# A change to a kernel

A Trainium2 kernel in raw Bass. Each change is traced through the code before it is run; then its result is given, and at the end why.

## The inputs

The reference program's inputs, by name, type and shape:

~~~text
x: float32 [8, 512, 256]
ctx_1024: float32 [8, 512, 256]
mask_BxS2_ff0: float32 [8, 512]
mask_Bx1xS_if1: int32 [8, 1, 512]
g_xattn: float32 [2]
g_ffn: float32 [2]
L0_xattn_Wq: float32 [256, 256]
L0_xattn_bq: float32 [256]
L0_xattn_Wk: float32 [256, 256]
L0_xattn_bk: float32 [256]
L0_xattn_Wv: float32 [256, 256]
L0_xattn_bv: float32 [256]
L0_xattn_Wp: float32 [256, 256]
L0_xattn_bp: float32 [256]
L0_ffn_gate_weight: float32 [32, 256]
L0_ffn_gate_up_proj: float32 [32, 384, 256]
L0_ffn_down_proj: float32 [32, 256, 192]
L1_xattn_Wq: float32 [256, 256]
L1_xattn_bq: float32 [256]
L1_xattn_Wk: float32 [256, 256]
L1_xattn_bk: float32 [256]
L1_xattn_Wv: float32 [256, 256]
L1_xattn_bv: float32 [256]
L1_xattn_Wo: float32 [256, 256]
L1_xattn_bo: float32 [256]
L1_ffn_wg: float32 [256, 8]
L1_ffn_w1: float32 [8, 256, 1024]
L1_ffn_b1: float32 [8, 1024]
L1_ffn_w2: float32 [8, 1024, 256]
L1_ffn_b2: float32 [8, 256]
~~~

## The kernel

This version passes the check below. Parts that the changes do not touch are left out, as marked.

~~~python
from contextlib import ExitStack
import concourse.bass as bass
from concourse import mybir
from concourse.alu_op_type import AluOpType as ALU
F32 = mybir.dt.float32
BF16 = mybir.dt.bfloat16
U32 = mybir.dt.uint32
I32 = mybir.dt.int32
ACT = mybir.ActivationFunctionType
AX = mybir.AxisListType
P = 128
B, S, D = 8, 512, 256
T = B * S
# ... lines 14 to 35 left out
def sb(c, ctx, name, shape, dt=F32):
    return ctx.enter_context(c.nc.sbuf_tensor(name, shape, dt))
class Semaphores:
# ... lines 39 to 45 left out
    def __exit__(self, *_):
# ... lines 47 to 50 left out
def wait(eng, sem, value):
    if isinstance(value, int) and value <= 0:
        return
    eng.wait_ge(sem, value)
# ... lines 55 to 69 left out
    c.before = sb(c, ctx, "before", [P, P], BF16)
# ... lines 71 to 127 left out
    pool.iota(ii[:, 200:200 + SPARE // P], pattern=[[P, SPARE // P]], base=T, channel_multiplier=1).then_inc(c.iota_s, 1)
    pool.iota(ii[:, 1:1 + NT], pattern=[[P, NT]], base=0, channel_multiplier=1)
    pool.iota(ii[:, 8:8 + E0], pattern=[[-CAP0, E0]], base=int(NOWHERE0), channel_multiplier=0)
    pool.iota(ii[:, 40:56].rearrange("p (k e) -> p k e", k=2), pattern=[[-SLOTS, 2], [-CAP1, E1]],
              base=int(NOWHERE1), channel_multiplier=0)
    pool.iota(ii[:, 256:256 + P], pattern=[[1, P]], base=0, channel_multiplier=0)
    pool.iota(ii[:, 512:512 + NT * (SLOTS // P)].rearrange("p (t h) -> p t h", t=NT), pattern=[[P, NT], [0, SLOTS // P]],
              base=0, channel_multiplier=0)
    pool.iota(ii[:, 384:385], pattern=[[1, 1]], base=1, channel_multiplier=1)
    pool.iota(ii[:, 400:400 + SLOTS // P].rearrange("p (e s) -> p e s", e=E0), pattern=[[0, E0], [P, CAP0 // P]],
              base=T + 1, channel_multiplier=1)
    pool.iota(ii[:, 56:64], pattern=[[1, E1]], base=0, channel_multiplier=0)
    n = CAP1 // P
    pool.iota(ii[:, 64:64 + E1 * n].rearrange("p (e s) -> p e s", e=E1),
              pattern=[[0, E1], [P, n]], base=0, channel_multiplier=1)
    pool.iota(ii[:, 128:128 + E1 * n].rearrange("p (e s) -> p e s", e=E1),
              pattern=[[CAP1, E1], [P, n]], base=0, channel_multiplier=1).then_inc(c.iota_s, 1)
    pool.wait_ge(c.tables, 1)
    for m in (c.ident, c.identb):
        pool.affine_select(out=m[:, :], in_=m[:, :], compare_op=ALU.not_equal, fill=1.0,
                           base=0, pattern=[[-1, P]], channel_multiplier=1)
    pool.affine_select(out=c.before[:, :], in_=c.before[:, :], compare_op=ALU.is_gt, fill=0.0,
                       base=0, pattern=[[1, P]], channel_multiplier=-1)
    pool.affine_select(out=c.hide_st[:, :], in_=c.hide_st[:, :], compare_op=ALU.is_ge, fill=HIDDEN,
                       base=0, pattern=[[1, P]], channel_multiplier=-1)
    pool.affine_select(out=c.hide_max[:, :], in_=c.hide_max[:, :], compare_op=ALU.is_ge, fill=HIDDEN,
                       base=0, pattern=[[-1, P]], channel_multiplier=1).then_inc(c.tables, 1)
    pool.wait_ge(c.tables, 2)
    pool.wait_ge(c.half_set, 1)
N_BANK = 2
# ... lines 158 to 176 stand in the diff
ONE_HOT_AT = (1, 4, 6, 7, 9, 10, 12, 14, 19, 20, 21, 22, 23, 24, 25, 26)
def whole_banks():
    return {u: ((u // NT, u % NT, 0),) for u in range(STEPS)}
def shared_banks():
    banks = {}
    for h in range(0, HEADS, 2):
        u = NT * h
        banks[u] = ((h, 0, 0), (h, 2, P))
        banks[u + 2] = ((h, 3, 0),)
        banks[u + 3] = ((h, 1, 0), (h + 1, 1, 2 * P))
        banks[u + 5] = ((h + 1, 0, 0), (h + 1, 2, P))
        banks[u + 7] = ((h + 1, 3, 0),)
    return banks
def score_banks(packed):
    banks = {}
    for g in range(GROUPS):
        if not packed:
            banks.update({16 * g + u: ((4 * g + u % 4, u // 4, 0),) for u in range(16)})
            continue
        for j, u in enumerate((0, 2, 3, 5)):
            banks[16 * g + u] = ((4 * g + j, 0, 0),)
        for j, u in enumerate((7, 8, 10, 11)):
            banks[16 * g + u] = ((4 * g + j, 3, 0), (4 * g + j, 1, P))
        for j, u in enumerate((13, 15)):
            banks[16 * g + u] = ((4 * g + 2 * j, 2, 0), (4 * g + 2 * j + 1, 2, 2 * P))
    return banks
class Layer:
    def __init__(self, c, ctx, layer):
        t_ = lambda name, shape, dt=F32: sb(c, ctx, f"{name}_{layer}", shape, dt)
        sem = lambda n: ctx.enter_context(c.nc.semaphore(f"{n}_{layer}"))
# ... lines 207 to 214 left out
        if layer:
            self.mask3 = t_("mask3", [P, B * S], BF16)
            self.maskc = t_("maskc", [P, B * NT])
# ... lines 218 to 226 left out
        self.w_in, self.b_in, self.l_in, self.stack_ones, self.w_ones, self.w_t, self.w_put, self.zeroed = (
            sem(n) for n in ("w_in", "b_in", "l_in", "stack_ones", "w_ones", "w_t", "w_put", "zeroed"))
# ... lines 229 to 244 left out
def attention(c, layer, a, x_in, ctx_in, mask, wq, bq, wk, bk, wv, bv, wp, bp, wroute, x_out, rows,
              qk_dram, mask_dram, tot0=None, token=None, slots=None, ffn=None):
    nc = c.nc
    causal = layer == 0
    E = E0 if layer == 0 else E1
    CAP = CAP0 if layer == 0 else CAP1
    W = W0 if layer == 0 else W1
    NSEL = 1 if layer == 0 else 2
# ... lines 253 to 257 left out
    ROW_SHIFT = STACK + 3 if causal else STACK
    ROWS = ROW_SHIFT + 3
    HALF = HEADS // 2
    MAX_BANKS = shared_banks() if causal else whole_banks()
    N_MAX = len(MAX_BANKS)
    MAX_NO = {u: i for i, u in enumerate(sorted(MAX_BANKS))}
    PACKED = causal
    SCORE_BANKS = score_banks(PACKED)
    N_SCORE = len(SCORE_BANKS)
    SCORE_NO = {u: i for i, u in enumerate(sorted(SCORE_BANKS))}
# ... lines 268 to 271 left out
    with ExitStack() as ctx:
        t_ = lambda name, shape, dt=F32: sb(c, ctx, f"{name}_{layer}", shape, dt)
        phase_sems = ctx.enter_context(Semaphores(nc))
        sem = lambda n: phase_sems(f"{n}_{layer}")
# ... lines 276 to 322 left out
        bank_ = lambda n: ctx.enter_context(nc.psum_tensor(f"{n}_{layer}", [P, 512], F32))
        work = [bank_(f"work{i}") for i in range(N_BANK)]
        mxb = [bank_(f"mxb{i}") for i in range(N_MX)]
        stb = [bank_(f"stb{i}") for i in range(N_ST)]
        ob = bank_("ob")
        if layer == 0:
            route_nat, bv3 = pt[0:E0, 0, 0:D], pt[:, 0, D:D + 3 * NC].rearrange("p (c r) -> p c r", c=NC)
            mrow = pt[0:B, 1, :]
            mparts = pt[0:B, 2:4, :].rearrange("p n s -> p (n s)").bitcast(BF16)[:, 0:3 * S].rearrange("p (r s) -> p r s", r=3)
            b_f = pt[0:3, 4, 0:D]
            b_h = [oT[0][0:3, :].bitcast(BF16)[:, r * D:(r + 1) * D] for r in range(3)]
            empty = pt[:, 5:10, :].rearrange("p n s -> p (n s)")[:, 0:SPARE // P * W1].rearrange("p (t w) -> p t w", w=W1)
            ii = on[:, :, :].rearrange("p t d -> p (t d)").bitcast(I32)
        names = ("x_in", "c_in", "res_in", "parts_out", "x_out", "scat0", "scat1", "shift_in0", "shift_in1",
                 "max_full", "max_free", "st_full", "st_free", "pt_free", "ob_evac",
                 "nchain", "stat_rdy", "pchain", "rstd_rdy", "xn_rdy", "hi_q", "hi_k", "rest_q", "rest_k", "mid_q", "mid_k",
                 "lo_q", "lo_k", "mchain0", "mchain1", "ochain", "nchain2", "stat2_rdy", "pchain2", "rstd2_rdy", "row_rdy",
                 "rchain", "lg_rdy", "ex_rdy", "sel_rdy", "idx_rdy", "mrdy", "gate_rdy", "row_out",
                 "hchain", "lo_rdy", "lchain", "blank_rdy", "blank_out", "place_rdy", "stored_in", "k_out", "ffn_in", "ichain")
        s = {n: sem(n) for n in names}
        full = {kind: sem(f"{kind}_full") for kind in PER_ITEM}
        evac = {kind: sem(f"{kind}_evac") for kind in PER_ITEM}
        stack_in = [[sem(f"stack_in{i}_{g}") for g in range(GROUPS)] for i in range(2)]
        N_STACK = 16 * (13 if causal else 12)
        block = ctx.enter_context(nc.Block(no_gpsimd_drain=True))
        ITERATIONS = range(-2, B + 2)
        FRONT = ("x", "q", "c", "k", "v")
        def item(it, k):
            return it + k if 0 <= it + k < B else None
        def bank_of(kind, t, b=None):
            if b == 0 and kind == "k":
                return stb[1 + t]
# ... lines 355 to 360 stand in the diff
            return kt * P if causal else 0
        def k_to(qt):
            return (qt + 1) * P if causal else S
        def quad(b, u):
            return (STEPS * b + u) // 4
        def slot(b, u):
            if PACKED:
                return SCORE_NO[u] % (N_SCORE // GROUPS)
            return quad(b, u) % (PT_SLOTS // 4) * 4 + u % 4
        def weights_of(b, g, kt, j):
            if not PACKED:
                return pt[:, slot(b, 16 * g + 4 * kt + j), q_from(kt):S]
            at, first = {0: (0, j), 1: (P, 4 + j), 2: (2 * P * (j % 2), 8 + j // 2), 3: (0, 4 + j)}[kt]
            return pt[:, first, at:at + S - q_from(kt)]
        @block.sync
        def _(sp):
            def load_x(n):
                wait(sp, s["xn_rdy"], n)
                sp.dma_start(xin[:, :, :], x_in[rows_of(n), :].rearrange("(t p) d -> p t d", p=P)).then_inc(s["x_in"], 16)
            def load_ctx(n):
                wait(sp, full["c"], 2 * n)
                sp.dma_start(crow[:, :, :], ctx_in[rows_of(n), :].rearrange("(t p) d -> p t d", p=P)).then_inc(s["c_in"], 16)
            def load_residual(b):
                wait(sp, s["x_out"], 16 * b)
                wait(sp, s["row_rdy"], b)
                sp.dma_start(xres[:, :, :], x_in[rows_of(b), :].rearrange("(t p) d -> p t d", p=P)).then_inc(s["res_in"], 16)
            def first_store():
                for side, ready, stored in ((1, s["lo_k"], s["k_out"]), (0, s["lo_q"], s["parts_out"])):
                    sp.wait_ge(ready, 1)
                    sp.dma_start(qk_dram[0][side].rearrange("r (c p) s -> p (r c) s", p=P),
# ... lines 391 to 398 left out
            def stack(n, g):
# ... lines 400 to 408 left out
                if causal:
                    sp.dma_start(kst[par][ROW_MASK:ROW_MASK + 3, 4 * g:4 * g + 4, :],
                                 mask_dram[:, n:n + 1, :].to_broadcast([3, 4, S])).then_inc(stack_in[par][g], 16)
            def shift(n, hf):
                sp.wait_ge(evac["shift"], 2 * n + hf + 1)
                for r in range(3):
                    sp.dma_start(qst[n % 2][ROW_SHIFT + r:ROW_SHIFT + r + 1, HALF * hf:HALF * hf + HALF, :],
                                 m3T[hf][HALF * r:HALF * (r + 1), :]).then_inc(s[f"shift_in{hf}"], 16)
# ... lines 417 to 421 left out
                sp.wait_ge(s["gate_rdy"], b + 1)
                sp.dma_start(rows[rows_of(b), :].rearrange("(t p) w -> p t w", p=P), rowb[0][:, :, :]).then_inc(s["row_out"], 16)
            load_x(0)
            load_ctx(0)
            if layer == 0:
                sp.dma_start(wk_s[:, :, :], wk.rearrange("(c p) n -> p c n", p=P)).then_inc(a.b_in, 16)
                for b_, s_ in ((bk, bk_s), (bq, bq_s)):
                    sp.dma_start(s_[:, :], b_.rearrange("(c p) -> p c", p=P), allow_slow_non_contiguous=True).then_inc(a.b_in, 16)
                for w, s_ in ((wq, wq_s), (wv, wv_s)):
                    sp.dma_start(s_[:, :, :], w.rearrange("(c p) n -> p c n", p=P)).then_inc(a.w_in, 16)
                sp.dma_start(mrow, mask).then_inc(a.l_in, 16)
                sp.dma_start(wp_s[:, :, :], wp.rearrange("(c p) n -> p c n", p=P)).then_inc(a.l_in, 16)
                sp.dma_start(bv_s[:, :], bv.rearrange("(c p) -> p c", p=P), allow_slow_non_contiguous=True).then_inc(a.l_in, 16)
                sp.dma_start(b_f, bp.partition_broadcast(3)).then_inc(a.l_in, 16)
                sp.dma_start(route_nat, wroute).then_inc(a.l_in, 16)
                sp.wait_ge(a.stack_ones, 1)
                ones = m3T[0][0:3, :].unsqueeze(1).to_broadcast([3, HEADS, S])
                sp.dma_start(kst[0][ROW_SHIFT:ROW_SHIFT + 3, :, :], ones).then_inc(a.w_ones, 16)
                sp.dma_start(qst[0][ROW_MASK:ROW_MASK + 3, :, :], ones).then_inc(a.w_ones, 16)
            load_ctx(1)
            load_x(1)
            if layer == 0:
                sp.wait_ge(a.m_rdy, 6)
                sp.dma_start(mask_dram.rearrange("r b s -> b r s"), mparts).then_inc(a.m_out, 16)
                sp.wait_ge(s["blank_rdy"], 1)
                sp.dma_start(slots.rearrange("(p h) o -> p (h o)", p=P), stored[:, :]).then_inc(s["blank_out"], 16)
            first_store()
            if layer == 0:
                sp.wait_ge(a.m_out, 16)
# ... lines 451 to 456 stand in the diff
                empty_store(c, sp, empty)
            load_residual(0)
            for it in ITERATIONS:
                prev, cur, nxt, nn, n3 = (item(it, k) for k in range(-1, 4))
# ... lines 461 to 482 stand in the diff
                if ffn and cur == B - 1:
                    sp.wait_ge(s["st_full"], N_SCORE * (B - 1))
                    for src, dst in zip(ffn, (a.w1, a.w2, a.b1, a.b2)):
                        sp.dma_start(dst, src, allow_slow_non_contiguous=True).then_inc(s["ffn_in"], 16)
                if layer == 0 and prev is not None:
                    store_rows(prev)
                if layer == 0 and cur == 0:
                    sp.wait_ge(c.empty_out, 16)
                if layer == 0 and cur is not None:
                    for dst in c.spares[cur::B]:
                        sp.dma_start(dst, c.blank[0:dst.shape[0], 0:dst.shape[1]]).then_inc(c.empty0, 16)
            if ffn:
                sp.wait_ge(s["ffn_in"], 64)
            if layer == 0:
                for par in range(2):
                    sp.wait_ge(s[f"scat{par}"], 16 * NSCAT * (LISTED // 2))
                sp.dma_start(stored[:, :], slots.rearrange("(p h) o -> p (h o)", p=P)).then_inc(s["stored_in"], 16)
                sp.wait_ge(s["stored_in"], 16)
            sp.wait_ge(s["x_out"], 16 * B)
            if layer == 0:
                sp.wait_ge(c.empty_out, 16)
                sp.wait_ge(a.w_ones1, 32)
                sp.wait_ge(s["row_out"], 16 * B)
                sp.wait_ge(c.empty0, 16 * len(c.spares))
        @block.tensor
        def _(pe):
            held = [None] * N_BANK
            def bank_free(kind, b, t):
                if kind == "k" and b == 0:
                    return
                bank = t if kind in ("q", "v") and b == 0 else BANK[kind, t]
                if held[bank]:
                    before, value = held[bank]
                    pe.wait_ge(evac[before], value)
                held[bank] = (kind, PER_ITEM[kind] * (b - LISTED if kind == "list" else b) + t + 1)
            def trip(kind, b, t, part):
# ... lines 519 to 574 left out
                    for i in range(NT):
                        for ci in range(NC):
                            done = pe.matmul(out[:, i * E:(i + 1) * E], yT[:, ci, i * P:(i + 1) * P], wr_s[:, ci, :],
                                             start=ci == 0, stop=ci == NC - 1)
                elif kind == "rank":
                    pe.wait_ge(s["sel_rdy"], b + 1)
                    for k in range(NSEL):
                        for i in range(NT + 1):
                            o = (k * (NT + 1) + i) * E
                            if i < NT:
                                done = pe.matmul(out[:, o:o + E], c.before[:, :], sel[:, k, i, :], start=True, stop=i == 0)
                            for ii in range(i):
                                done = pe.matmul(out[:, o:o + E], c.onesb[:, :], sel[:, k, ii, :],
                                                 start=i == NT and ii == 0, stop=ii == i - 1)
                elif kind == "list":
                    pe.wait_ge(s["lo_rdy"], 4 * (b - LISTED) + part + 1)
                    for k in range(8):
                        done = pe.matmul(out[:, N_HI * part:N_HI * (part + 1)], lo1[part % 2][:, k, :], hv[part % 2][:, k, :],
                                         start=k == 0, stop=k == 7)
                else:
                    pe.wait_ge(s["mrdy"], 2 * b + t + 1)
                    for qt in range(NT):
                        done = pe.matmul(out[0:3 * HALF, qt * P:(qt + 1) * P],
                                         m3[t][:, qt, :, :].rearrange("p r h -> p (r h)"), c.identb[:, :], start=True, stop=True)
                if part == 1 or kind not in TWO_PARTS:
                    done.then_inc(full[kind], 1)
            def maxima(n, u):
                par = n % 2
                rows_used = STACK + 3 if causal else STACK
                if u % 16 == 0:
# ... lines 605 to 618 stand in the diff
                        last = pe.matmul(out[:, nk - P:nk], c.identb[:, :], c.hide_max[:, :], start=False, stop=True)
                last.then_inc(s["max_full"], 1)
            def scores(b, u):
                par = b % 2
                if u % 32 == 0:
                    pe.wait_ge(s[f"shift_in{u // 32}"], 48 * (b + 1))
# ... lines 625 to 630 stand in the diff
                    to = at if PACKED else q_from(kt)
                    last = pe.matmul(bank[:, to:to + S - q_from(kt)], kst[par][0:ROWS, h, kt * P:(kt + 1) * P],
                                     qst[par][0:ROWS, h, q_from(kt):S], start=True, stop=not causal)
                    if causal:
                        last = pe.matmul(bank[:, to:to + P], c.identb[:, :], c.hide_st[:, :], start=False, stop=True)
                last.then_inc(s["st_full"], 1)
            def values(b, g, call):
                at = sorted(VALUE_CALLS)[call]
                if g == 0 and call == 0:
                    pe.wait_ge(evac["v"], 2 * b + 2)
                scored = sum(u < 16 * (g + 1) and u // 16 == g and {kt for _, kt, _ in SCORE_BANKS[u]} <= USED[at] for u in SCORE_BANKS)
                pe.wait_ge(s["st_free"], N_SCORE * b + N_SCORE // GROUPS * g + scored)
                if call == 0:
                    wait(pe, s["ob_evac"], 4 * b + g)
                for kt in VALUE_CALLS[at]:
                    for j in range(4):
                        last = pe.matmul(ob[32 * j:32 * j + 32, q_from(kt):S], va[b % 3][:, kt, 4 * g + j, :],
                                         weights_of(b, g, kt, j), start=kt == 0, stop=kt == VALUE_CALLS[max(VALUE_CALLS)][-1],
                                         tile_position=(0, 32 * j))
                last.then_inc(s["pt_free"], 1)
            def first():
                for kind in ("c", "k", "x", "q", "v"):
                    for t in range(2):
                        for part in range(2 if kind in TWO_PARTS else 1):
                            trip(kind, 0, t, part)
            def set_up():
                pe.wait_ge(a.l_in, 80)
                for cc in range(NC):
                    last = pe.transpose(stb[0][:, cc * E0:(cc + 1) * E0], route_nat[:, cc * P:(cc + 1) * P], c.ident[0:E0, 0:E0])
                last.then_inc(a.w_t, 1)
                pe.wait_ge(a.bv_rdy, 2)
                for ci in range(NC):
                    last = pe.matmul(ob[0:3, 0:D], bv3[:, ci, :], wp_s[:, ci, :], start=ci == 0, stop=ci == NC - 1)
                last.then_inc(a.bv_out, 1)
            if layer == 0:
                pe.wait_ge(c.tables, 2)
            first()
            if layer == 0:
                set_up()
            for it in ITERATIONS:
                prev, cur, nxt = (item(it, k) for k in range(-1, 2))
                if it == 0:
                    pe.wait_ge(a.va_ones, 1)
                    if layer == 0:
                        pe.wait_ge(c.made, 1)
                        pe.wait_ge(a.b_chain, N_SPLIT + 2)
# ... lines 677 to 686 stand in the diff
                        if u >= at and (u - at) % 16 == 0 and cur is not None:
                            values(cur, (u - at) // 16, call)
                    if u in TRIPS:
                        kind, k, t, part, _ = TRIPS[u]
                        if item(it, k) is not None and (kind != "list" or layer == 0 and item(it, k) >= LISTED) and (kind not in FRONT or item(it, k) > 0):
                            trip(kind, item(it, k), t, part)
        @block.scalar
        def _(act):
            def exps(b, u):
                if u not in SCORE_BANKS:
                    return
                no = N_SCORE * b + SCORE_NO[u]
                if PACKED and u % 16 in (0, 7):
                    wait(act, s["pt_free"], N_CALL * b + u // 16 * 2 - (1 if u % 16 == 0 else 0))
                if not PACKED and u % 4 == 0:
                    last = quad(b, u) - PT_SLOTS // 4
                    wait(act, s["pt_free"], last // (4 // len(VALUE_CALLS)) + 1)
                act.wait_ge(s["st_full"], no + 1)
                q0 = 0 if PACKED else q_from(SCORE_BANKS[u][0][1])
                act.activation(pt[:, slot(b, u), q0:S], stb[no % N_ST][:, q0:S], ACT.Exp, scale=SCALE).then_inc(s["st_free"], 1)
            def outputs(b, g):
                act.wait_ge(s["pt_free"], N_CALL * b + len(VALUE_CALLS) * (g + 1))
                wait(act, full["o"], 4 * b + g - 1)
                act.activation(oT[g % 2][:, :], ob[:, :], ACT.Copy).then_inc(s["ob_evac"], 1)
            def evacuate(kind, b, t):
                src = bank_of(kind, t, b)
                act.wait_ge(full[kind], 2 * b + t + 1)
                if kind == "x":
                    wait(act, full["q"], 2 * b)
# ... lines 716 to 774 left out
            def shift_out(n, hf):
                act.wait_ge(full["shift"], 2 * n + hf + 1)
# ... lines 777 to 780 left out
                act.activation(m3T[hf][:, :], bank_of("shift", hf)[0:3 * HALF, :], ACT.Copy).then_inc(evac["shift"], 1)
            def route(b):
                act.wait_ge(s["lg_rdy"], b + 1)
                act.activation(ex[:, :, :], lgs[:, :, :], ACT.Exp).then_inc(s["ex_rdy"], 1)
            if layer == 0:
                constants_scalar(c, act)
            evacuate("c", 0, 0)
            evacuate("c", 0, 1)
            for i in range(NT):
                norm1_apply(0, i)
            evacuate("x", 0, 0)
            evacuate("x", 0, 1)
            if layer == 0:
                act.wait_ge(a.b_in, 48)
            evacuate("k", 0, 0)
            evacuate("k", 0, 1)
            evacuate("q", 0, 0)
            evacuate("q", 0, 1)
            middle(0, 1)
            middle(0, 0)
            evacuate("v", 0, 0)
            evacuate("v", 0, 1)
            for it in ITERATIONS:
                prev, cur, nxt, nn, n3 = (item(it, k) for k in range(-1, 4))
                nn = nn or None
                if layer == 0 and it == 0:
                    act.wait_ge(c.empty_out, 16)
                    act.wait_ge(a.m_out, 16)
                    act.wait_ge(a.b_chain, N_SPLIT + 2)
                for u in range(STEPS):
                    if cur is not None:
                        exps(cur, u)
                    if u == 3 and nn is not None:
# ... lines 814 to 822 stand in the diff
                    if u in (33, 34, 35, 36) and prev is not None:
                        norm2_apply(prev, u - 33)
                    if u == 3 and prev is not None:
                        outputs(prev, 3)
                    if u in (19, 35, 51) and cur is not None:
                        outputs(cur, u // 16 - 1)
                    if u == 47 and prev is not None:
                        route(prev)
                    if u in TRIPS:
                        kind, k, t, part, _ = TRIPS[u]
                        ours = kind in ("x", "c", "n", "y") or kind in ("q", "k", "v") and part == 1
                        if ours and item(it, k) is not None and (kind not in FRONT or item(it, k) > 0):
                            evacuate(kind, item(it, k), t)
        @block.vector
        def _(dve):
            def norm1_stats(n, i):
                if i == 0:
                    dve.wait_ge(s["x_in"], 16 * (n + 1))
                dve.bn_stats(st6[:, i, :], xin[:, i, :]).then_inc(s["nchain"], 1)
            def norm1_mean(n):
                dve.wait_ge(s["nchain"], (NT + 1) * n + NT)
                for i in range(NT):
                    last = dve.bn_aggr(mv[:, i, :], st6[:, i, :])
                last.then_inc(s["nchain"], 1)
# ... lines 847 to 855 stand in the diff
                                             AX.X, ALU.max, negate=True)
                else:
                    for h, qt, at in MAX_BANKS[u]:
                        last = dve.tensor_reduce(nmx[:, qt, h:h + 1], got[:, at:at + k_to(qt)], AX.X, ALU.max, negate=True)
                last.then_inc(s["max_free"], 1)
            def shift_part(n, hf, r):
                heads = slice(HALF * hf, HALF * hf + HALF)
                link, at = s[f"mchain{hf}"], 4 * n + 2 * r
                if r == 0:
                    dve.wait_ge(s["max_free"], N_MAX * n + N_MAX // 2 * (hf + 1))
                    wait(dve, full["shift"], 2 * n + hf - 1)
                else:
                    dve.wait_ge(link, at)
                cast = dve.tensor_copy(m3[hf][:, :, r, :], nmx[:, :, heads])
                if r == 2:
                    cast.then_inc(s["mrdy"], 1)
                else:
                    cast.then_inc(link, 1)
                    dve.wait_ge(link, at + 1)
                    dve.tensor_tensor(nmx[:, :, heads], nmx[:, :, heads], m3[hf][:, :, r, :], ALU.subtract).then_inc(link, 1)
            def normalise(b, g):
                src = bank_of("o", g)[:, :].rearrange("p (t j c) -> p t j c", t=NT, j=4)
                dve.wait_ge(full["o"], 4 * b + g + 1)
                dve.reciprocal(rec4[:, :, :], src[:, :, :, DH]).then_inc(s["ochain"], 1)
                if g == 0:
                    wait(dve, full["n"], 2 * b)
                dve.wait_ge(s["ochain"], 4 * b + g + 1)
                dve.tensor_tensor(on[:, :, 4 * DH * g:4 * DH * (g + 1)].rearrange("p t (j d) -> p t j d", j=4), src[:, :, :, 0:DH],
                                  rec4[:, :, :].unsqueeze(3).to_broadcast([P, NT, 4, DH]), ALU.mult).then_inc(evac["o"], 1)
            def add_residual(b, t):
# ... lines 886 to 901 left out
            def route(b, link):
                lg = bank_of("lg", 0)[:, 0:NT * E].rearrange("p (t e) -> p t e", t=NT)
                got = bank_of("rank", 0)[:, 0:NSEL * (NT + 1) * E].rearrange("p (k t e) -> p k t e", k=NSEL, t=NT + 1)
# ... lines 905 to 953 left out
                elif link == 9:
                    dve.wait_ge(full["rank"], b + 1)
                    for k in range(NSEL):
                        last = dve.tensor_tensor(pos[:, k, :, :], got[:, k, 0:NT, :],
                                                 base[:, k, :].unsqueeze(1).to_broadcast([P, NT, E]), ALU.add)
                elif link == 10:
                    dve.tensor_tensor(base[:, :, :], got[:, :, NT, :], base[:, :, :], ALU.add).then_inc(evac["rank"], 1)
# ... lines 961 to 1016 left out
            def enlist(b):
                got = bank_of("list", 0)[:, 0:NT * N_HI].rearrange("p (t h) -> p t h", t=NT)
# ... lines 1019 to 1021 left out
                dve.tensor_scalar(part_[:, :, :], got, 0.0, float(S * b), ALU.is_gt, ALU.mult)
                dve.tensor_tensor(listed[:, :, :], got, listed[:, :, :], ALU.add).then_inc(evac["list"], 1)
# ... lines 1024 to 1045 left out
                        dve.tensor_tensor(mrow, mrow, mparts[:, r, :], ALU.subtract).then_inc(a.m_rdy, 1)
                dve.memset(bp3[:, :], 0.0)
                dve.memset(base[:, :, :], 0.0)
                dve.memset(stored[:, :], 0.0).then_inc(s["blank_rdy"], 1)
                dve.memset(listed[:, :, :], 0.0).then_inc(a.zeroed, 1)
            def set_up_bias():
                dve.wait_ge(a.w_t, 1)
                dve.tensor_copy(wr_s[:, :, :], stb[0][:, 0:NC * E0].rearrange("p (c e) -> p c e", c=NC)).then_inc(a.w_put, 1)
                dve.tensor_scalar(b_f, b_f, c.gates[0:3, 0:1], None, ALU.mult).then_inc(a.b_chain, 1)
                dve.wait_ge(a.bv_out, 1)
                dve.wait_ge(a.b_chain, 1)
                dve.tensor_tensor(b_f, b_f, ob[0:3, 0:D], ALU.add).then_inc(a.b_chain, 1)
                dve.wait_ge(a.zeroed, 1)
                dve.wait_ge(a.b_chain, 2)
                for link in range(N_SPLIT):
                    split_bias(c, dve, a, bp3, b_f, b_h, link, 2)
            if layer == 0:
                dve.memset(c.mhalf[:, :], -0.5).then_inc(c.half_set, 1)
                dve.memset(m3T[0][:, :], 1.0).then_inc(a.stack_ones, 1)
            else:
                dve.memset(base[:, :, :], 0.0).then_inc(a.zeroed, 1)
            for i in range(NT):
                norm1_stats(0, i)
            norm1_mean(0)
            if layer == 0:
                constants_vector(c, dve, ii, empty)
                set_up()
            split_first()
            for it in ITERATIONS:
                done, prev, cur, nxt, nn, n3 = (item(it, k) for k in range(-2, 4))
# ... lines 1076 to 1094 stand in the diff
                        norm1_stats(n3, u - 9)
                    if u == 13 and n3 is not None:
                        norm1_mean(n3)
                    if u in (17, 22) and prev is not None:
                        add_residual(prev, (17, 22).index(u))
                    if u in (23, 24, 26, 27) and prev is not None:
                        norm2_stats(prev, (23, 24, 26, 27).index(u))
                    if u == 28 and cur is not None:
# ... lines 1103 to 1112 stand in the diff
                        route(prev, u - 45)
                    if 48 <= u < 54 and prev is not None:
                        route(prev, u - 46)
                    if u == 53 and prev is not None:
                        route(prev, 8)
                    if u == 54 and prev is not None:
                        route(prev, 9)
                        route(prev, 10)
                    if u == 55 and cur is not None:
                        normalise(cur, 2)
                    if 56 <= u < 45 + N_LINK and prev is not None:
                        route(prev, u - 45)
            if token is not None:
                dve.wait_ge(s["lchain"], B - LISTED)
                dve.scalar_tensor_tensor(out=part_[:, :, :], in0=listed[:, :, :], scalar=0.0, in1=c.tile_no[:, :].rearrange("p (t h) -> p t h", t=NT),
                                         op0=ALU.is_gt, op1=ALU.mult).then_inc(s["lchain"], 1)
                dve.wait_ge(s["lchain"], B - LISTED + 1)
                dve.tensor_tensor(listed[:, :, :], listed[:, :, :], part_[:, :, :], ALU.add).then_inc(s["lchain"], 1)
                dve.wait_ge(s["lchain"], B - LISTED + 2)
                dve.tensor_reduce(found[:, :], listed[:, :, :].rearrange("p t h -> p h t"), AX.X, ALU.add).then_inc(s["lchain"], 1)
                dve.wait_ge(s["lchain"], B - LISTED + 3)
                dve.wait_ge(s["stored_in"], 16)
                dve.tensor_tensor(found[:, :], found[:, :], stored[:, :], ALU.add).then_inc(s["lchain"], 1)
                dve.wait_ge(s["lchain"], B - LISTED + 4)
                dve.scalar_tensor_tensor(out=missing[:, :], in0=found[:, :], scalar=0.0, in1=c.spare1[:, :],
                                         op0=ALU.is_equal, op1=ALU.mult).then_inc(s["lchain"], 1)
                dve.wait_ge(s["lchain"], B - LISTED + 5)
                dve.scalar_tensor_tensor(out=token[:, :], in0=found[:, :], scalar=-1.0, in1=missing[:, :],
                                         op0=ALU.add, op1=ALU.add).then_inc(s["lchain"], 1)
            if tot0 is not None:
                dve.wait_ge(evac["rank"], B)
# ... lines 1144 to 1153 left out
        def _(pool):
# ... lines 1155 to 1204 left out
            for it in ITERATIONS:
                done, prev, nn, n3 = item(it, -2), item(it, -1), item(it, 2), item(it, 3)
                nn = nn or None
                for u in range(STEPS):
# ... lines 1209 to 1218 left out
                    if u == 14 and n3 is not None:
                        norm1(n3)
# ... lines 1221 to 1226 left out
                    if u == 61 and n3 is not None:
                        rest(n3, 0)
            if layer:
                for par in range(2):
                    pool.wait_ge(s[f"scat{par}"], 16 * NSCAT * (B // 2))
def experts0(c, table, gate_up, down, x, token, a, mask, wq, bq, wk, bk, wv, bv, wp, bp, wroute):
# ... lines 1233 to 1237 left out
    with ExitStack() as ctx:
# ... lines 1239 to 1256 left out
        bank = [ctx.enter_context(nc.psum_tensor(f"e0_bank{i}", [P, 512], F32)) for i in range(7)]
        x_b, gu_b, dn_b, g_b, u_b, y_b = bank[0], bank[1:3], bank[3], bank[4], bank[5], bank[6]
# ... lines 1259 to 1264 left out
        mcol_i, mcol = t_("mcol_i", [B * NT, P], I32), t_("mcol", [B * NT, P])
        block = ctx.enter_context(nc.Block(no_gpsimd_drain=True))
        @block.sync
        def _(sp):
# ... lines 1269 to 1290 left out
        def _(pe):
            def set_up(e):
                m = e - 4
                wait(pe, a.w_put, m)
# ... lines 1295 to 1300 left out
                elif m == 4:
                    pe.wait_ge(a.m_t, 2)
                    pe.transpose(put_b[:, 0:B * NT], mcol[:, :], c.ident[0:B * NT, 0:B * NT]).then_inc(a.w_t, 1)
# ... lines 1304 to 1360 left out
        def _(act):
# ... lines 1362 to 1377 left out
        def _(dve):
# ... lines 1379 to 1397 left out
            def set_up(e):
# ... lines 1399 to 1414 left out
                elif e < 7:
                    dve.wait_ge(a.w_t, e - 3)
                    dve.tensor_copy((a.wq, a.wk, a.wv)[e - 4][:, :, :], put_b[:, :].rearrange("p (c n) -> p c n", c=NC)).then_inc(a.w_put, 1)
                elif e == 7:
                    dve.wait_ge(a.w_t, 4)
                    dve.tensor_scalar(a.wp[:, :, :], put_b[:, :].rearrange("p (c n) -> p c n", c=NC), c.gates[:, 1:2], None, ALU.mult).then_inc(a.w_put, 1)
                elif e == 8:
                    dve.wait_ge(a.w_t, 5)
                    dve.tensor_copy(a.maskc[:, :], put_b[:, 0:B * NT]).then_inc(a.w_put, 1)
                    dve.wait_ge(a.w_put, 4)
# ... lines 1425 to 1451 left out
        def _(pool):
# ... lines 1453 to 1474 left out
def experts1(c, a, rows, w1, w2, x, out):
# ... lines 1476 to 1478 left out
    with ExitStack() as ctx:
# ... lines 1480 to 1501 left out
        at = lambda per, b, extra=0: count(per, b[0], b[1], extra)
        block = ctx.enter_context(nc.Block())
        @block.sync
        def _(sp):
# ... lines 1506 to 1522 left out
        def _(pe):
# ... lines 1524 to 1573 left out
        def _(act):
# ... lines 1575 to 1600 left out
        def _(dve):
# ... lines 1602 to 1661 left out
        def _(pool):
# ... lines 1663 to 1698 left out
def program(nc, a, out):
    with ExitStack() as ctx:
# ... lines 1701 to 1708 left out
        mask_dram = dram("mask_parts", (3, B, S), BF16)
# ... lines 1710 to 1729 left out
def kernel(**inputs):
# ... lines 1731 to 1739 left out
    out = nc.dram_tensor("out_x", (B, S, D), F32, kind="ExternalOutput").ap()
# ... lines 1741 to 1743 left out
~~~

## The check

Each version is built for the chip and then run in the instruction-level simulator with its race detector on. The run must end, and the outputs must be finite and agree with the reference within bounds. A version can fail by a data race, a semaphore race, a deadlock, NaN or inf, wrong values, a read of memory that it has not written, or a refusal by the build. The simulator fills memory that was never written with NaN and refuses most reads of bytes that still belong to an earlier tile.

## Change 1, to the kernel above

~~~diff
--- before.py
+++ after.py
@@ -158,19 +158,18 @@
 N_MX, N_ST = 2, 3
 TRIPS = {
     0: ("c", 2, 0, 0, 0), 1: ("c", 2, 1, 0, 1),
-    3: ("k", 2, 0, 0, 0), 4: ("k", 2, 0, 1, 0), 17: ("shift", 0, 1, 0, 1),
+    3: ("k", 2, 0, 0, 0), 4: ("k", 2, 0, 1, 0), 5: ("shift", 0, 1, 0, 1),
     18: ("list", -2, 0, 0, 0), 20: ("list", -2, 0, 1, 0), 25: ("list", -2, 0, 2, 0), 28: ("list", -2, 0, 3, 0),
     8: ("o", -1, 3, 0, 1), 9: ("k", 2, 1, 0, 0), 11: ("n", -1, 0, 0, 1), 12: ("k", 2, 1, 1, 0), 13: ("n", -1, 1, 0, 1),
     15: ("p", -1, 0, 0, 0), 16: ("p", -1, 0, 1, 0), 19: ("p", -1, 1, 0, 1), 21: ("p", -1, 1, 1, 1),
     24: ("x", 3, 0, 0, 1), 27: ("o", 0, 0, 0, 1), 31: ("x", 3, 1, 0, 0), 32: ("v", 2, 0, 0, 1), 35: ("v", 2, 0, 1, 1),
-    49: ("shift", 1, 0, 0, 0), 39: ("o", 0, 1, 0, 0), 40: ("y", -1, 0, 0, 1), 41: ("y", -1, 1, 0, 0),
+    36: ("shift", 1, 0, 0, 0), 39: ("o", 0, 1, 0, 0), 40: ("y", -1, 0, 0, 1), 41: ("y", -1, 1, 0, 0),
     43: ("v", 2, 1, 0, 1), 45: ("lg", -1, 0, 0, 0), 47: ("v", 2, 1, 1, 1), 51: ("q", 3, 0, 0, 1), 52: ("rank", -1, 0, 0, 0),
     53: ("q", 3, 0, 1, 1), 55: ("o", 0, 2, 0, 0), 56: ("q", 3, 1, 0, 1), 60: ("q", 3, 1, 1, 1)}
 PER_ITEM = {"x": 2, "q": 2, "c": 2, "k": 2, "v": 2, "o": 4, "n": 2, "p": 2, "y": 2, "lg": 1, "rank": 1, "shift": 2, "list": 1}
 TWO_PARTS = ("q", "k", "v", "p")
 BANK = {(kind, t): bank for kind, _, t, _, bank in TRIPS.values()}
 STEPS = 64
-BEHIND = 15
 N_HI = SLOTS // P
 LISTED = 6
 SCATTER_AT = {6: (0, 4), 23: (4, 8), 30: (8, 20), 43: (20, 32)}
@@ -355,6 +354,13 @@
             if b == 0 and kind in ("q", "v"):
                 return work[t]
             return work[BANK[kind, t]]
+        EARLY = sum(u < 64 for u in MAX_BANKS)
+        def max_bank(n, u):
+            i = MAX_NO[u]
+            if n == 0 and i < EARLY:
+                ring = (*mxb, *stb)
+                return ring[i % len(ring)], i - len(ring) + 1
+            return mxb[i % N_MX], N_MAX * n + i - N_MX + 1
         def rows_of(b):
             return slice(b * S, (b + 1) * S)
         def q_from(kt):
@@ -451,6 +457,8 @@
                 sp.wait_ge(a.w_ones, 32)
             for g in range(GROUPS):
                 stack(0, g)
+                if g == 0:
+                    load_x(2)
             if layer == 0:
                 sp.dma_start(kst[1][ROW_SHIFT:ROW_SHIFT + 3, :, :], ones).then_inc(a.w_ones1, 16)
                 sp.dma_start(qst[1][ROW_MASK:ROW_MASK + 3, :, :], ones).then_inc(a.w_ones1, 16)
@@ -461,22 +469,24 @@
                 nn = nn or None
                 if nxt:
                     stack(nxt, 3)
+                if cur is not None:
+                    shift(cur, 1)
                 if nn is not None and nn + 1 < B:
                     load_ctx(nn + 1)
-                if cur is not None:
-                    shift(cur, 1)
-                if n3 is not None and n3 + 1 < B:
+                if n3 is not None and 2 < n3 + 1 < B:
                     load_x(n3 + 1)
                 if nn is not None:
                     parts_store(nn)
                     stack(nn, 0)
+                if nxt == 0:
+                    shift(nxt, 0)
                 if prev is not None:
                     store(prev)
                 if nn is not None:
                     stack(nn, 1)
                 if prev is not None and cur is not None:
                     load_residual(cur)
-                if nxt is not None:
+                if nxt:
                     shift(nxt, 0)
                 if nn is not None:
                     stack(nn, 2)
@@ -605,14 +615,16 @@
                     pe.wait_ge(stack_in[par][u // 16], N_STACK * (n // 2 + 1))
                     if n == 0 and u == 0:
                         pe.wait_ge(a.w_ones, 32)
+                        if causal:
+                            pe.wait_ge(a.w_put, 1)
                     if causal and n == 1 and u == 0:
                         pe.wait_ge(a.w_ones1, 32)
                 if u not in MAX_BANKS:
                     return
-                no = N_MAX * n + MAX_NO[u]
-                wait(pe, s["max_free"], no - N_MX + 1)
+                bank, freed = max_bank(n, u)
+                wait(pe, s["max_free"], freed)
                 for h, qt, at in MAX_BANKS[u]:
-                    out, nk = mxb[no % N_MX][:, at:at + k_to(qt)], k_to(qt)
+                    out, nk = bank[:, at:at + k_to(qt)], k_to(qt)
                     last = pe.matmul(out, qst[par][0:rows_used, h, qt * P:(qt + 1) * P], kst[par][0:rows_used, h, 0:nk],
                                      start=True, stop=not causal)
                     if causal:
@@ -625,6 +637,8 @@
                 if u not in SCORE_BANKS:
                     return
                 no = N_SCORE * b + SCORE_NO[u]
+                if no == 0:
+                    pe.wait_ge(s["max_free"], EARLY)
                 wait(pe, s["st_free"], no - N_ST + 1)
                 bank = stb[no % N_ST]
                 for h, kt, at in SCORE_BANKS[u]:
@@ -677,10 +691,8 @@
                 for u in range(STEPS):
                     if cur is not None:
                         scores(cur, u)
-                    if u < BEHIND and cur is not None:
-                        maxima(cur, u + STEPS - BEHIND)
-                    if u >= BEHIND and nxt is not None:
-                        maxima(nxt, u - BEHIND)
+                    if nxt is not None:
+                        maxima(nxt, u)
                     for call, at in enumerate(sorted(VALUE_CALLS)):
                         if u == at - 16 and prev is not None:
                             values(prev, GROUPS - 1, call)
@@ -814,9 +826,9 @@
                         middle(nn, 0)
                     if u == 21 and nn is not None:
                         middle(nn, 1)
-                    if u == 18 and cur is not None:
+                    if u == 6 and cur is not None:
                         shift_out(cur, 1)
-                    if u == 50 and nxt is not None:
+                    if u == 37 and nxt is not None:
                         shift_out(nxt, 0)
                     if u in (16, 17, 18, 20) and n3 is not None:
                         norm1_apply(n3, (16, 17, 18, 20).index(u))
@@ -847,9 +859,8 @@
                 dve.wait_ge(s["nchain"], (NT + 1) * (n + 1))
                 dve.tensor_scalar(minus1[:, :], mv[:, :, 0], -1.0, None, ALU.mult).then_inc(s["stat_rdy"], 1)
             def maxima(n, u):
-                no = N_MAX * n + MAX_NO[u]
-                got = mxb[no % N_MX]
-                dve.wait_ge(s["max_full"], no + 1)
+                got, _ = max_bank(n, u)
+                dve.wait_ge(s["max_full"], N_MAX * n + MAX_NO[u] + 1)
                 (h, qt, _), *others = MAX_BANKS[u]
                 if others and others[0][1] == qt:
                     last = dve.tensor_reduce(nmx[:, qt, h:h + 2], got[:, 0:2 * k_to(qt)].rearrange("p (h k) -> p h k", h=2),
@@ -1076,19 +1087,15 @@
                 for u in range(STEPS):
                     if layer == 0 and it == -2 and u == 14:
                         set_up_bias()
-                    if u < BEHIND and cur is not None and u + STEPS - BEHIND in MAX_BANKS:
-                        maxima(cur, u + STEPS - BEHIND)
-                    if u >= BEHIND and nxt is not None and u - BEHIND in MAX_BANKS:
-                        maxima(nxt, u - BEHIND)
+                    if nxt is not None and u in MAX_BANKS:
+                        maxima(nxt, u)
                     if layer == 0 and done is not None and done >= LISTED:
                         if u in ONE_HOT_AT:
                             one_hot(done, ONE_HOT_AT.index(u) // 4, ONE_HOT_AT.index(u) % 4)
                         if u == 29:
                             enlist(done)
-                    if u in (15, 16) and cur is not None:
-                        shift_part(cur, 1, u - 15)
-                    if u == 16 and cur is not None:
-                        shift_part(cur, 1, 2)
+                    if u < 3 and cur is not None:
+                        shift_part(cur, 1, u)
                     if u == 8 and prev is not None:
                         normalise(prev, 3)
                     if u in (9, 10, 11, 12) and n3 is not None:
@@ -1103,10 +1110,8 @@
                         normalise(cur, 0)
                     if u == 29 and prev is not None:
                         norm2_mean(prev)
-                    if u in (47, 48) and nxt is not None:
-                        shift_part(nxt, 0, u - 47)
-                    if u == 48 and nxt is not None:
-                        shift_part(nxt, 0, 2)
+                    if u in (32, 33, 34) and nxt is not None:
+                        shift_part(nxt, 0, u - 32)
                     if u == 39 and cur is not None:
                         normalise(cur, 1)
                     if u in (45, 46) and prev is not None:
~~~

### Trace

1. Hunks, in the diff's order.
 - TRIPS: "shift" hf 1 moves from step 17 to 5 (work bank 1); "shift" hf 0 from 49 to 36 (work bank 0). BEHIND goes.
 - EARLY and `max_bank`: item 0 maxima rotate over `(*mxb, *stb)`, five banks; later items stay on mxb.
 - SP preamble: `load_x(2)` after `stack(0, 0)`.
 - SP loop: `shift(cur, 1)` ahead of `load_ctx`; `load_x` for 2 skipped; `shift(0, 0)` earlier.
 - PE maxima: `a.w_put` wait, new bank and freed value.
 - PE scores: wait `max_free` >= EARLY at no 0.
 - PE loop: `maxima(nxt, u)` in phase.
 - ACT: shift_out at 6 and 37.
 - DVE maxima: bank from `max_bank`; loop in phase; shift_part hf 1 at 0..2, hf 0 at 32..34.

2. Counts. Layer 0: `shared_banks` has per head pair the steps u, u+2, u+3, u+5, u+7, so 5 x 8 = 40 entries. Layer 1: `whole_banks` gives 64. All are below 64, so EARLY is 40 or 64 and every maximum of item 0 is in the ring.

3. Are ring reuses ordered? For n = 0, i = 5 the bank is mxb[0] again, freed = 5-5+1 = 1, which means i = 0 was reduced. For i = 20 the value is 16, covering i = 15. For i = 39 it is 35, covering i = 34. DVE increments `max_free` once per entry, in order, and selects its bank with the same function.

4. The change of ring at item 1: i = 0 takes mxb[0], freed = 40-1 = 39. Its previous user was i = 35, needing 36. i = 1 takes mxb[1], freed 40; the previous user was i = 36, needing 37. Layer 1: mxb[0] last held i = 60 and mxb[1] i = 61; the waits are 63 and 64. Both are wide enough.

5. Can maxima in stb meet a score? `scores(0, 0)` is at it = 0, and `if no == 0: pe.wait_ge(s["max_free"], EARLY)` holds PE until DVE has read all of item 0 out of stb. The exps read only after `st_full`. TensorE matmuls complete in program order, so PE's own writes do not cross. The line closes it.

6. Who else used stb before it = -1? In layer 0 `set_up` transposes into stb[0]; DVE copies it out with `.then_inc(a.w_put, 1)` at it = -2, step 14, and PE now waits `a.w_put` >= 1 before `maxima(0, 0)`. Within layer 0 the printed lines increment that semaphore once (the experts0 increments belong to the weights being prepared for the other layer), and the DVE producer precedes everything DVE does at it = -1, so no cycle arises. stb[1] and stb[2] held k of item 0. `first_store` waits `s["lo_k"]` >= 1, the last of the k parts, before storing; the stack load follows and PE waits `stack_in`. The exact waits of `stack` and of the split are left out; the chain as far as printed runs through the k evacuation.

7. Can `load_x(2)` in the preamble block SP for ever? It waits `xn_rdy` >= 2, item 1 normalised. At it = -2, n3 = 1: DVE stats at 9..12 need `x_in` 32, from load_x(1), already issued; mean at 13; Pool norm1 at 14; ACT apply at 16..20. PE at it = -2 runs no maxima (nxt is None) and its printed ACT counterpart waits for SP only at it = 0. `stack(0, 1..3)` and `w_ones1`, now behind it, are first needed at it = -1. The loop then skips 2 by `2 < n3 + 1` and issues 3 at it = -1, so `x_in` keeps its order. Pool's preamble is left out.

8. Shift chain of hf 1, item 0, at it = 0. DVE step 0: maxima(1, 0), then shift_part(0, 1, 0) waiting max_free 40; r = 1 waits mchain1 2; r = 2 waits 4 and increments mrdy to 2. PE step 5 waits mrdy 2, and bank 1 is free after c t = 1, which ACT evacuates at step 1. ACT step 6 waits full shift 2. SP `shift(0, 1)` waits evac 2, then scores(0, 32) waits shift_in1 48. DVE's first three steps need PE only to step 2. No cycle.

9. Shift of hf 0, at step 36: DVE 32..34 waits 40n+20, half the entries, all at u < 32 (32 of 64 in layer 1). mrdy 2n+1. Bank 0 was held by x t = 1 (step 31, ACT evacuates at 31), and the next holder o at 39 waits ACT's 37. The full order remains (0,0), (0,1), (1,0), so counts 1, 2, 3 keep their meaning, and m3 waits 2n+hf-1 still name the previous use of that half.

10. nmx has one copy. maxima(nxt, 0..2) writes heads 0 and 1 (layer 1: head 0) while shift_part(cur, 1) handles heads 8..15. Heads 8 on are rewritten from step 32; heads 0..7 of cur were cast at steps 32..34 of the trip before. Could heads 8 written at step 32 meet shift_part(nxt, 0)? That takes heads 0..7 only. The slices are disjoint, and reads precede rewrites on the one DVE queue, with a wait on `max_full` in between.

11. qst and kst. shift(nxt, 0) overwrites rows of item prev; the PE transposes it depends on, at step 36 of it = cur, come after every score of prev. Maxima read rows below ROW_SHIFT, so a shift DMA does not overlap them. maxima(cur) now ends before it = cur, earlier than before relative to stack(nn, g). The stack's waits are left out; scores of the same item remain the later reader.

12. SP order in a middle trip, it = 3: stack(4,3); shift(3,1) at about step 6; load_ctx(6) after c of 5; load_x(7) after norm of 6 at 20; parts_store(5), stack(5,0); store(2); stack(5,1); residual; shift(4,0) at 37; stack(5,2). PE at step 0 needs stack(4,0) and shift_in0 of 3, both issued at it = 2; step 32 needs stack(4,2), also it = 2; step 48 needs stack(4,3), first in this trip. At it = -1, shift(0,0) follows stack(1,0), whose k and q inputs do not need it. At it = 7, nxt is None and only hf 1 of item 7 remains.

13. m3T[0] is the source of the `w_ones1` DMAs, and shift_out(0, 0) rewrites it, now at 37 instead of 50. Lines 777 to 780, where a wait would sit, are left out; the DMAs are still issued before the loop, so a wait there can be met.

14. Is BEHIND used elsewhere? The printed uses are all replaced; unseen ones cannot be judged.

15. Weighing. No printed line yields a cycle, a missing order or an unwritten read. The riskiest new access is item 0's maxima in stb, closed by the `max_free` >= EARLY wait, the `w_put` wait and the stack chain. What remains is the hidden waits around m3T and the stb[1..2] evacuation. The forecast is a pass.

Verdict before the run: it passes the check (chance of passing: 86 in 100).

### Result

The version passed the check. It also gave the right result on a Trainium2 chip.

## Why change 1 passed

A near version failed with a data race:

~~~text
PsumBankConflict: PSUM bank conflict (core 0): DVE READ(stb0_0) and the earlier PE WRITE(stb0_0) both use PSUM bank 4, partitions 0-31, and nothing orders them: the earlier instruction is PE instruction #214 and engine DVE is only synchronized with PE instructions through #205.
Prior Instruction I-1138 :  PE Matmult out=[dt.float32@stb0_0_set:[[512, 128], [1, 128]]] in=[dt.bfloat16@hide_st_set:[[128, 128], [1, 128]], dt.bfloat16@identb_set:[[128, 128], [1, 128]]] start_tensor_calc=False stop_tensor_calc=True tile_size=(128, 128) tile_position=(0, 0)  update:S[st_full_0]++1
[cut]
~~~

From that version to this one:

~~~diff
--- before.py
+++ after.py
@@ -638,4 +638,6 @@
                     return
                 no = N_SCORE * b + SCORE_NO[u]
+                if no == 0:
+                    pe.wait_ge(s["max_free"], EARLY)
                 wait(pe, s["st_free"], no - N_ST + 1)
                 bank = stb[no % N_ST]
~~~

The weak point is item 0's maxima borrowing `stb`, the banks the scores use. `ring = (*mxb, *stb)` puts every maximum with `i % 5 == 2` in `stb[0]`; in layer 0 the last is i = 37 of 40. At the first score, `wait(pe, s["st_free"], no - N_ST + 1)` asks for -2, which `wait` drops, so PE has no reason there to let DVE finish.

The near version lacks only `pe.wait_ge(s["max_free"], EARLY)`. Its message shows the result: PE instruction #214, a `hide_st` matmul that increments `st_full_0`, wrote `stb0_0`, and a DVE read of the same bank came with DVE synchronised only through #205. The reader is likely the i = 37 reduction and the writer the score with `no == 0`; the message names neither.

With the line, PE holds until all 40 maxima (64 in layer 1) are reduced. The message supplies the ordering rule. The Trainium skill's PSUM page says two engines on one bank and quadrant at once raise a collision error; the near version on a chip: not run. The earlier tenant of `stb[0]`, the route transpose, is closed by `pe.wait_ge(a.w_put, 1)`.

The trace in hindsight. Step 5 decided it: it cites the wait that the near version lacks.

Step 7 is false in "waits for SP only at it = 0": ACT also has `act.wait_ge(a.b_in, 48)` before its loop, fed by SP's DMAs. That wait is met before `load_x(2)`, so the conclusion stands.

Step 10 is false in "writes heads 0 and 1": in layer 0 the entries at steps 0 and 2 touch head 0 alone; head 1 first comes at step 3. Heads 8..15 stay disjoint.

Steps 6, 7, 11, 12, 13 and 14 rested partly on left-out lines: `stack`, the splits, Pool's start and the waits near `shift_out`. The pass settles for this version that they hold in the simulator, and the chip gave the right result.

To carry over. When a prologue borrows another stage's PSUM banks, check that the owner's first write waits for the borrower's last read; a ring wait whose first values are zero or below gives no such order.
